# Attention with residual, then top-2 routed and shared expert feed-forward

A Trainium2 kernel in raw Bass, and a series of changes to it. Each change is traced through the code, then its result is given.

The kernel runs in blocks: `project` computes query and key projections, `attention` forms softmax weights, applies them to the normalised input, adds the residual and routes each token of a 128-token tile to two of eight experts, and `routed` and `shared` evaluate the expert layers. In each block the engines run their own `pipeline` calls; `pipeline` groups steps in pairs, issues short stretches of equal pairs straight and runs longer ones as a `Fori` loop. `Tile` carries a pair index and a parity, and most SBUF buffers exist once per parity. Inside a block engines are ordered by semaphores: `Count` expects `per` increments per tile above a primed lead, and `Loads` expects 16 per DMA on one semaphore per parity. In `attention` the PSUM tensor `t_ps` serves in turn for transposes, and `gate_ps` and `rank_ps` hold the eight-column gate and rank products.

## The inputs

The reference program's inputs, by name, type and shape:

~~~text
x: float32 [4, 1024, 1024]
ctx_1024: float32 [4, 1024, 512]
L0_xattn_Wq: float32 [128, 512]
L0_xattn_bq: float32 [128]
L0_xattn_Wk: float32 [128, 512]
L0_xattn_bk: float32 [128]
L0_ffn_gate_w: float32 [8, 1024]
L0_ffn_w1: float32 [8, 704, 1024]
L0_ffn_w2: float32 [8, 1024, 704]
L0_ffn_w3: float32 [8, 704, 1024]
L0_ffn_sw1: float32 [704, 1024]
L0_ffn_sw2: float32 [1024, 704]
L0_ffn_sw3: float32 [704, 1024]
L0_ffn_expert_bias: float32 [8]
~~~

## The kernel

This version passes the check below. Parts that the changes do not touch are left out, as marked.

~~~python
from contextlib import ExitStack
import numpy as np
import concourse.bass as bass
import concourse.mybir as mybir
from concourse.alu_op_type import AluOpType as ALU
F32 = mybir.dt.float32
F32R = mybir.dt.float32r
BF16 = mybir.dt.bfloat16
I32 = mybir.dt.int32
U32 = mybir.dt.uint32
ACT = mybir.ActivationFunctionType
AX = mybir.AxisListType.X
P = 128
B, L, D = 4, 1024, 1024
TOK = B * L
NT = TOK // P
C, DH = 512, 128
CC = C // P
DC = D // P
BT = L // P
E, HID = 8, 704
HALF = HID // 2
HC = -(-HID // P)
HTAIL = HID - (HC - 1) * P
TOPK = 2
REG = TOK + P
ET = TOPK * TOK // P + E - 1
IDLE = E - 1
GROWS = E * REG + IDLE * P
EPS = 1e-5
DMA_RING = 8192
GROUP = 512
class Count:
    def __init__(self, ctx, nc, name, per=1, first=0, lead=24):
        self.sem = ctx.enter_context(nc.semaphore(name))
        self.per, self.first, self.lead = per, first, lead
    def prime(self, eng):
        eng.sem_inc(self.sem, self.per * self.lead)
    def wait(self, eng, tile, k=None):
        k = self.per if k is None else k
        eng.wait_ge(self.sem, (tile - self.first + self.lead) * self.per + k)
    def inc(self, ins):
        ins.then_inc(self.sem, 1)
class Loads:
    def __init__(self, ctx, nc, name, n=1, first=0, lead=4):
        self.sems = [ctx.enter_context(nc.semaphore(f"{name}{p}")) for p in (0, 1)]
        self.n, self.first, self.lead = n, first // 2, lead
    def prime(self, eng):
        for s in self.sems:
            eng.sem_inc(s, 16 * self.n * self.lead)
    def wait(self, eng, tile):
        eng.wait_ge(self.sems[tile.par], (tile.half - self.first + 1 + self.lead) * 16 * self.n)
    def inc(self, ins, tile):
        ins.then_inc(self.sems[tile.par], 16)
class Tile:
    def __init__(self, half, par):
        self.half, self.par = half, par
        self.at = half * 2 + par
    def __add__(self, n):
        q, par = divmod(self.par + n, 2)
        return Tile(self.half + q, par)
    def __sub__(self, n):
        return self + (-n)
def settled(eng, spare):
    eng.sem_inc(spare, 1)
def pipeline(eng, stages, body, unroll=1):
    lo = min(a - o for o, a, b in stages.values())
    hi = max(b - o for o, a, b in stages.values())
    lo -= lo % 2
    shift = -lo // 2
    def on(s):
        return frozenset(n for n, (o, a, b) in stages.items() if a <= s + o < b)
    pairs = [(on(s), on(s + 1)) for s in range(lo, hi, 2)]
    at = 0
    while at < len(pairs):
        end = at
        while end < len(pairs) and pairs[end] == pairs[at]:
            end += 1
        def both(half):
            for par in (0, 1):
                if pairs[at][par]:
                    body(Tile(half - shift, par), pairs[at][par])
        if end - at < 2 * unroll:
            both(at)
            at += 1
        else:
            turns = (end - at) // unroll
            with eng.Fori(0, turns) as turn:
                for n in range(unroll):
                    both(turn * unroll + (at + n))
            at += turns * unroll
def build(nc, x, ctxt, wq, wk, bq, bk, gate_w, ebias, w13, w2, sw13, sw2, out):
    xt_d = nc.dram_tensor("xt_d", [NT, P, D], F32, kind="Internal").ap()
    x1_d = nc.dram_tensor("x1_d", [TOK, D], F32, kind="Internal").ap()
    rows_d = nc.dram_tensor("rows_d", [GROWS, D], BF16, kind="Internal").ap()
    y_d = nc.dram_tensor("y_d", [ET * P, D], BF16, kind="Internal").ap()
    q_d, k_d = (nc.dram_tensor(n, [NT, P, P], F32, kind="Internal").ap() for n in ("q_d", "k_d"))
    with ExitStack() as ctx:
        def keep(name, shape, dt):
            return ctx.enter_context(nc.sbuf_tensor(name, shape, dt))
        kept = {
            "ident_f": keep("ident_f", [P, P], F32),
            "ident_b": keep("ident_b", [P, P], BF16),
            "ones_b": keep("ones_b", [P, P], BF16),
            "dest_all": keep("dest_all", [P, NT, TOPK], F32),
            "before": keep("before", [P, P], BF16),
            "gw": keep("gw", [P, DC, E], F32),
            "eb": keep("eb", [P, E], F32),
            "index8": keep("index8", [P, E], F32),
# ... lines 110 to 113 left out
            "spare": ctx.enter_context(nc.semaphore("spare")),
            "seen": [keep(f"seen{p}", [P, E], BF16) for p in (0, 1)],
        }
        place = -(-nc.sbuf_base // 32) * 32
        att_l = keep("att_l", [P, 2 * BT, L], F32R)
        weights = ExpertWeights(nc, ctx, place, w13, w2)
        with ExitStack() as first:
            keys = [first.enter_context(nc.sbuf_tensor(n, [P, 2 * L], F32R)) for n in ("k_h", "k_l")]
            expd = first.enter_context(nc.sbuf_tensor("expd", [P, L], F32))
            qf = [first.enter_context(nc.sbuf_tensor(f"qf{p}", [P, P], F32)) for p in (0, 1)]
# ... lines 124 to 130 left out
class ExpertWeights:
    DMAS = 4
    def __init__(self, nc, ctx, place, w13, w2):
# ... lines 134 to 139 left out
        self.tail = ctx.enter_context(nc.sbuf_tensor("wd_tail", [HTAIL, 2, D], BF16))
        self.d_w = [ctx.enter_context(nc.semaphore(f"d_we{p}")) for p in (0, 1)]
    def load(self, eng, e):
        up, down, done = self.up[:, e % 2], self.down[:, e % 2], self.d_w[e % 2]
        for cs in (slice(0, DC // 2), slice(DC // 2, DC)):
            eng.dma_start(up[:, cs, :], self.w13[e][:, cs, :]).then_inc(done, 16)
        eng.dma_start(down, self.w2[e][0:(HC - 1) * P, :].rearrange("(c p) n -> p c n", p=P)).then_inc(done, 16)
        eng.dma_start(self.tail[:, e % 2, :], self.w2[e][(HC - 1) * P:HID, :]).then_inc(done, 16)
    def wait(self, eng, e):
        eng.wait_ge(self.d_w[e % 2], (e // 2 + 1) * 16 * self.DMAS)
class SharedWeights:
    def __init__(self, nc, ctx, place, sw13, sw2, xt_d):
        def sb(name, shape, dt):
            return ctx.enter_context(nc.sbuf_tensor(name, shape, dt))
# ... lines 154 to 188 left out
def project(nc, sems, kept, keys, qf, d_q, expd, ctxt, weights, biases, outs, gate_w, ebias, rows_d):
    with ExitStack() as ctx:
        def sb(name, shape, dt):
            return ctx.enter_context(nc.sbuf_tensor(name, shape, dt))
        def pair(name, shape, dt):
            return [sb(f"{name}{p}", shape, dt) for p in (0, 1)]
        NG = TOK // GROUP
# ... lines 196 to 201 left out
        acc = [ctx.enter_context(nc.psum_tensor(f"acc{p}", [P, 2, GROUP], F32)) for p in (0, 1)]
        zeros = sb("idle_zeros", [P, D], BF16)
        d_const = sems.enter_context(nc.semaphore("d_const"))
        d_idle = sems.enter_context(nc.semaphore("d_idle"))
        c_const = sems.enter_context(nc.semaphore("c_const"))
        d_first = sems.enter_context(nc.semaphore("d_first"))
        c_first = sems.enter_context(nc.semaphore("c_first"))
        d_w = sems.enter_context(nc.semaphore("d_w"))
        c_w = sems.enter_context(nc.semaphore("c_w"))
# ... lines 211 to 216 left out
        with nc.Block() as block:
# ... lines 218 to 241 left out
            def _(eng):
# ... lines 243 to 247 left out
                def step(now, on):
                    if "load" in on:
                        t = now + 3
                        a_hi.wait(eng, t.at - 2)
                        v_lo.wait(eng, t.at - 2)
                        d_c.inc(eng.dma_start(cf[t.par][:], ctxt[t.at]), t)
                    if "idle" in on:
                        eng.dma_start(kept["gw"][:], gate_w).then_inc(d_const, 16)
                        eng.dma_start(kept["eb"][:], ebias.broadcast_to([P, E])).then_inc(d_const, 16)
                        eng.wait_ge(c_const, 1)
                        for i in range(IDLE):
                            r = E * REG + i * P
                            eng.dma_start(rows_d[r:r + P, :], zeros[:]).then_inc(d_idle, 16)
                    if "first" in on:
                        for t in (0, 1):
                            d_res.wait(eng, Tile(0, t))
                        eng.dma_start(expd[:].rearrange("p (t n) -> p t n", n=P),
                                      outs[1][0:BT].rearrange("t p n -> p t n")).then_inc(d_first, 16)
                        for t in (0, 1):
                            d_q.inc(eng.dma_start(qf[t][:], outs[0][t]), Tile(0, t))
                    if "out" in on:
                        a_res.wait(eng, now.at)
                        for i in (0, 1):
                            d_res.inc(eng.dma_start(
                                outs[i][bass.ts(now.at, GROUP // P)].rearrange("t p n -> p t n"),
                                res[now.par][:, i].rearrange("p (t n) -> p t n", n=P)), now)
# ... lines 274 to 285 left out
                def step(now, on):
                    if "hi" in on:
                        t = now + 2
                        d_c.wait(eng, t)
                        p_acc.wait(eng, t.at - 2)
                        a_hi.inc(eng.copy(ch[t.par][:], cf[t.par][:]))
                    if "res" in on:
                        p_acc.wait(eng, now.at)
                        d_res.wait(eng, now - 2)
                        eng.activation(res[now.par][:, 0], acc[now.par][:, 0], ACT.Identity, bias=bias[:, 0:1])
                        a_res.inc(eng.activation(res[now.par][:, 1], acc[now.par][:, 1], ACT.Identity,
                                                 bias=bias[:, 1:2]))
                    if "first" in on:
                        eng.wait_ge(d_first, 16)
                        eng.copy(keys[0][:, 0:L], expd[:]).then_inc(c_first, 1)
# ... lines 301 to 306 left out
                def step(now, on):
                    if "first" in on:
                        eng.wait_ge(c_first, 1)
                        eng.tensor_tensor(keys[1][:, 0:L], expd[:], keys[0][:, 0:L].bitcast(F32),
                                          ALU.subtract).then_inc(c_first, 1)
                    a_hi.wait(eng, now.at)
                    v_lo.inc(eng.tensor_tensor(cl[now.par][:], cf[now.par][:], ch[now.par][:].bitcast(F32),
                                               ALU.subtract))
# ... lines 315 to 327 left out
                def step(now, on):
                    a_hi.wait(eng, now.at)
                    a_res.wait(eng, now.at - 2)
                    products(now, ((w_h, ch), (w_l, ch)), True)
                    v_lo.wait(eng, now.at)
                    ins = products(now, ((w_h, cl),), False)
                    p_acc.inc(ins)
                pipeline(eng, {"mm": (0, 0, NG)}, step)
def attention(nc, sems, kept, keys, qf, d_q, expd, att_l, weights, x, q_d, k_d, x1_d, xt_d, rows_d):
    with ExitStack() as ctx:
        def sb(name, shape, dt):
            return ctx.enter_context(nc.sbuf_tensor(name, shape, dt))
        def ps(name, shape, dt):
            return ctx.enter_context(nc.psum_tensor(name, shape, dt))
# ... lines 342 to 396 left out
        p_mm = count("p_mm")
        v_x1 = count("v_x1", per=4)
        v_x2 = count("v_x2")
        p_x2t = count("p_x2t")
        a_x2t = count("a_x2t")
        p_gate = count("p_gate")
        v_gcopy = count("v_gcopy")
        a_sig = count("a_sig")
        v_route = count("v_route", per=11)
        p_rank = count("p_rank")
        v_rcopy = count("v_rcopy")
        v_dest = count("v_dest", per=6)
        a_disp = count("a_disp")
        a_qh, a_kh = count("a_qh"), count("a_kh", first=BT)
        g_ql, g_kl = count("g_ql"), count("g_kl", first=BT)
        p_en = count("p_en")
        v_max = count("v_max")
        a_exp = count("a_exp")
        v_inv = count("v_inv")
        a_att = count("a_att")
        p_att = count("p_att")
        a_atth = count("a_atth")
        v_attl = count("v_attl")
        K_LEAD = 2 * BT + 2
        E_LEAD = BT + 2
        def energies(t, sums):
            return e_ps if sums or t.par == 0 else o_ps[1]
        def columns(half, t):
            return half[:, bass.ds(t.at & BT, BT), bass.ds((t.at & (BT - 1)) * P, P)]
        with nc.Block() as block:
            @block.sync
            def _(eng):
                for s in (d_x, d_xr, d_k):
                    s.prime(eng)
                def step(now, on):
                    if "st" in on:
                        t = now - 1
                        v_x1.wait(eng, t.at, 1)
                        d_x1.inc(eng.dma_start(x1_d[bass.ts(t.at, P), :], x1[:]), t)
                    if "st2" in on:
                        t = now - 2
                        a_x2t.wait(eng, t.at)
                        d_x2t.inc(eng.dma_start(xt_d[t.at], x2t[:].rearrange("p c n -> p (c n)")), t)
                    if "xr" in on:
                        t = now
                        v_x1.wait(eng, t.at - 1, 1)
                        d_xr.inc(eng.dma_start(xr[:], x[t.at]), t)
                    if "x" in on:
                        t = now + 3
                        v_xn.wait(eng, t.at - 2)
                        d_x.inc(eng.dma_start(xs[t.par][:], x[t.at]), t)
                    for name, off, dst, src, sem, hi, lo in (("k", K_LEAD + 1, kf, k_d, d_k, a_kh, g_kl),
                                                             ("q", E_LEAD + 2, qf, q_d, d_q, a_qh, g_ql)):
                        if name in on:
                            t = now + off
                            hi.wait(eng, t.at - 2)
                            lo.wait(eng, t.at - 2)
                            sem.inc(eng.dma_start(dst[t.par][:], src[t.at]), t)
                pipeline(eng, {"k": (K_LEAD + 1, BT, NT), "q": (E_LEAD + 2, 2, NT), "x": (3, 0, NT),
                               "xr": (0, 0, NT), "st": (-1, 0, NT), "st2": (-2, 0, NT)}, step)
                for t in (NT - 2, NT - 1):
                    d_x1.wait(eng, Tile(t // 2, t % 2))
                    d_x2t.wait(eng, Tile(t // 2, t % 2))
            @block.gpsimd
            def _(eng):
                for s in (*g_rstd, g_ql, g_kl):
                    s.prime(eng)
                def deviation(t, i):
                    (v_x1 if i else v_xstat).wait(eng, t.at)
                    (v_x2 if i else v_xn).wait(eng, t.at - 2)
                    g_rstd[i].inc(eng.tensor_tensor(ve[i][t.par][:], mv[i][t.par][:, 1:2], eps[:], ALU.add))
                    g_rstd[i].wait(eng, t.at, 1)
                    g_rstd[i].inc(eng.tensor_tensor(rstd[i][t.par][:], ve[i][t.par][:], half_neg[:],
                                                    ALU.pow))
                def step(now, on):
# ... lines 472 to 484 left out
                    if "weights" in on:
                        p_mm.wait(eng, now.at - 2)
                        weights.load(eng, 0)
                    if "k" in on:
# ... lines 489 to 502 left out
            def _(eng):
                for s in (a_xth, a_x2t, a_sig, a_disp, a_qh, a_kh, a_exp, a_att, a_atth):
                    s.prime(eng)
                def step(now, on):
# ... lines 507 to 511 left out
                    if "xt" in on:
                        t = now + 1
                        p_xt.wait(eng, t.at)
                        p_mm.wait(eng, t.at - 2)
                        a_xth.inc(eng.copy(xnt_h[t.par][:], t_ps[:]))
                    if "disp" in on:
# ... lines 518 to 525 left out
                    if "sm" in on:
                        t = now + E_LEAD - 1
                        v_max.wait(eng, t.at)
                        v_inv.wait(eng, t.at - 2)
                        a_att.wait(eng, t.at - 1)
                        a_exp.inc(eng.activation(expd[:], energies(t, "mm_last" in on)[:], ACT.Exp, bias=nmax[t.par][:],
                                                 accum_out=rsum[t.par][:]))
                    if "ta" in on:
                        t = now + E_LEAD - 2
                        p_att.wait(eng, t.at)
                        p_mm.wait(eng, t.at - BT - 1)
                        a_atth.inc(eng.copy(columns(att_h, t), t_ps[:].rearrange("p (c n) -> p c n", n=P)))
                    if "x2t" in on:
                        t = now - 1
                        p_x2t.wait(eng, t.at)
                        p_gate.wait(eng, t.at - 1)
                        d_x2t.wait(eng, t - 1)
                        a_x2t.inc(eng.copy(x2t[:], t_ps[:]))
                    if "sm" in on:
                        t = now + E_LEAD - 1
                        v_inv.wait(eng, t.at)
                        p_att.wait(eng, t.at - 1)
                        a_att.inc(eng.activation(att[:], expd[:], ACT.Copy, scale=rinv[t.par][:]))
                    if "k" in on:
                        t = now + K_LEAD
                        d_k.wait(eng, t)
                        p_en.wait(eng, t.at - BT - 1)
                        a_kh.inc(eng.copy(k_h[:, bass.ts(t.at & (2 * BT - 1), P)], kf[t.par][:]))
                    if "q" in on:
                        t = now + E_LEAD + 1
                        d_q.wait(eng, t)
                        p_en.wait(eng, t.at - 2)
                        a_qh.inc(eng.copy(q_h[t.par][:], qf[t.par][:]))
                pipeline(eng, {"k": (K_LEAD, BT, NT), "q": (E_LEAD + 1, 0, NT), "xt": (1, 0, NT),
                               "ta": (E_LEAD - 2, 0, NT), "sm": (E_LEAD - 1, 0, NT), "mm_last": (-1, 0, NT),
                               "sig": (-2, 0, NT), "x2t": (-1, 0, NT), "disp": (-3, 0, NT), "sent": (-4, 0, NT)}, step)
            @block.vector
            def _(eng):
                for s in (v_xstat, v_xn, v_xtl, v_x1, v_x2, v_gcopy, v_route, v_rcopy, v_dest,
                          v_max, v_inv, v_attl, d_x1, d_x2t):
                    s.prime(eng)
                def stats(src, i, t, counts, k0):
                    for h in (0, 1):
                        counts.inc(eng.bn_stats(bs[i][t.par][:, h, :], src[:, h * 512:(h + 1) * 512]))
                    counts.wait(eng, t.at, k0 + 2)
                    settled(eng, spare)
                    counts.inc(eng.bn_aggr(mv[i][t.par][:], bs[i][t.par][:].rearrange("p a b -> p (a b)")))
                def normalize(dst, src, i, t, counts):
                    counts.inc(eng.tensor_scalar(dst, src, mv[i][t.par][:, 0:1], rstd[i][t.par][:, 0:1],
                                                 ALU.subtract, ALU.mult))
                def step(now, on):
                    if "x1" in on:
                        t = now - 1
                        p_mm.wait(eng, t.at)
                        d_x1.wait(eng, t - 1)
                        g_rstd[1].wait(eng, t.at - 2, 1)
                        d_xr.wait(eng, t)
                        v_x1.inc(eng.tensor_tensor(x1[:], o_ps[t.par][:], xr[:], ALU.add))
                    if "gcopy" in on:
                        t = now - 2
                        p_gate.wait(eng, t.at)
                        if "rcopy" in on:
                            p_rank.wait(eng, t.at - 1)
                        a_sig.wait(eng, t.at - 2)
                        v_gcopy.inc(eng.tensor_copy(logit[t.par][:], gate_ps))
                    if "rcopy" in on:
                        t = now - 3
                        p_rank.wait(eng, t.at)
                        v_rcopy.inc(eng.tensor_copy(rank[t.par][:], rank_ps))
                    if "x1" in on:
                        t = now - 1
                        v_x1.wait(eng, t.at, 1)
                        stats(x1, 1, t, v_x1, 1)
                    if "xt" in on:
                        t = now + 1
                        a_xth.wait(eng, t.at)
                        v_xtl.inc(eng.tensor_tensor(xnt_l[t.par][:].rearrange("p c n -> p (c n)"), t_ps[:],
                                                    xnt_h[t.par][:].rearrange("p c n -> p (c n)").bitcast(F32),
                                                    ALU.subtract))
                    if "sm" in on:
                        t = now + E_LEAD - 1
                        p_en.wait(eng, t.at)
                        a_exp.wait(eng, t.at - 2)
                        v_max.inc(eng.tensor_reduce(nmax[t.par][:], energies(t, "mm_last" in on)[:], AX, ALU.max, negate=True))
                    if "x1" in on:
                        t = now - 1
                        g_rstd[1].wait(eng, t.at)
                        p_x2t.wait(eng, t.at - 2)
                        a_disp.wait(eng, t.at - 2)
                        normalize(x2[t.par][:], x1[:], 1, t, v_x2)
                    if "dest" in on:
                        t = now - 3
# ... lines 618 to 634 left out
                    if "sm" in on:
                        t = now + E_LEAD - 1
                        a_exp.wait(eng, t.at)
                        a_att.wait(eng, t.at - 2)
                        v_inv.inc(eng.reciprocal(rinv[t.par][:], rsum[t.par][:]))
                    if "ta" in on:
# ... lines 641 to 644 left out
                    if "xs" in on:
                        t = now + 2
                        d_x.wait(eng, t)
                        g_rstd[0].wait(eng, t.at - 2, 1)
                        stats(xs[t.par], 0, t, v_xstat, 0)
                    if "route" in on:
# ... lines 651 to 659 left out
                        a_disp.wait(eng, t.at - 2)
                        link(eng.tensor_scalar(score[p][:], sig_e[p][:], 1.0, None, ALU.add))
                        link(eng.reciprocal(score[p][:], score[p][:]))
                        link(eng.tensor_tensor(sel[p][:], score[p][:], eb[:], ALU.add))
                        settled(eng, spare)
                        link(eng.max(top[p][:], sel[p][:]))
                        settled(eng, spare)
                        link(eng.max_index(top_i[p][:], top[p][:], sel[p][:]))
                        link(eng.tensor_copy(top_e[p][:], top_i[p][:, 0:TOPK]))
                        for k in range(TOPK):
                            link(eng.tensor_scalar(one_hot[k][p][:], index8[:], top_e[p][:, k:k + 1], None,
                                                   ALU.is_equal))
                        p_rank.wait(eng, t.at - 2)
                        link(eng.tensor_tensor(mask[p][:], one_hot[0][p][:], one_hot[1][p][:], ALU.add))
                        for k in range(TOPK):
                            link(eng.tensor_tensor_reduce(junk[p][:, 0:E], one_hot[k][p][:], score[p][:], 1.0,
                                                          0.0, ALU.mult, ALU.add, wsc[p][:, k:k + 1]))
                    if "xn" in on:
                        t = now + 2
                        g_rstd[0].wait(eng, t.at)
                        p_xt.wait(eng, t.at - 1)
                        normalize(xn[:], xs[t.par][:], 0, t, v_xn)
                pipeline(eng, {"x1": (-1, 0, NT), "gcopy": (-2, 0, NT), "rcopy": (-3, 0, NT),
                               "xt": (1, 0, NT), "ta": (E_LEAD - 2, 0, NT),
                               "sm": (E_LEAD - 1, 0, NT), "mm_last": (-1, 0, NT), "xs": (2, 0, NT), "route": (-2, 0, NT),
                               "dest": (-3, 0, NT), "sent": (-5, 0, NT), "xn": (2, 0, NT)}, step)
            @block.tensor
            def _(eng):
                for s in (p_xt, p_mm, p_x2t, p_gate, p_rank, p_en, p_att):
                    s.prime(eng)
                def transposes(src):
                    for c in range(DC):
                        ins = eng.transpose(t_ps[:, c * P:(c + 1) * P], src[:, c * P:(c + 1) * P], ident_f[:])
                    return ins
                def sums(t, chunks):
                    parity = t.at & BT
                    for c in chunks:
                        for xt, at in ((xnt_h, att_h), (xnt_h, att_l), (xnt_l, att_h)):
                            for h in (0, 1):
                                ins = eng.matmul(o_ps[t.par][:, h * 512:(h + 1) * 512], xt[t.par][:, c, :],
                                                 at[:, parity + c, h * 512:(h + 1) * 512],
                                                 start=(c == 0 and xt is xnt_h and at is att_h),
                                                 stop=(c == DC - 1 and xt is xnt_l))
                    return ins
                def copied(now, on):
                    if "ta_last" in on:
                        v_attl.wait(eng, now.at + E_LEAD - 3)
                    if "x2t_last" in on:
                        v_gcopy.wait(eng, now.at - 2)
                    if "rank_last" in on:
                        v_rcopy.wait(eng, now.at - 3)
                def step(now, on):
# ... lines 712 to 716 left out
                    if "mm" in on:
                        t = now
                        v_xtl.wait(eng, t.at)
                        v_attl.wait(eng, t.at | (BT - 1))
                        v_x1.wait(eng, t.at - 2, 1)
                        sums(t, range(0, 3))
                    if "ta" in on:
                        t = now + E_LEAD - 2
                        a_att.wait(eng, t.at)
                        if "xt" in on:
                            v_xtl.wait(eng, now.at + 1)
# ... lines 728 to 730 left out
                    if "mm" in on:
                        sums(now, range(3, 6))
                    if "x2t" in on:
                        t = now - 1
                        v_x2.wait(eng, t.at)
                        if "ta" in on:
                            v_attl.wait(eng, now.at + E_LEAD - 2)
                        elif "xt" in on:
                            v_xtl.wait(eng, now.at + 1)
                        else:
                            copied(now, on)
                        p_x2t.inc(transposes(x2[t.par]))
                    if "mm" in on:
                        p_mm.inc(sums(now, range(6, DC)))
                    if "x2t" in on:
                        t = now - 1
                        a_x2t.wait(eng, t.at)
                        for c in range(DC):
                            ins = eng.matmul(gate_ps, x2t[:, c, :], gw[:, c, :], start=(c == 0),
                                             stop=(c == DC - 1))
                        p_gate.inc(ins)
                    if "rank" in on:
                        t = now - 2
                        v_route.wait(eng, t.at)
                        v_dest.wait(eng, t.at - 1, 1)
                        if "x2t" in on:
                            a_x2t.wait(eng, t.at + 1)
                        else:
                            copied(now, on)
                        eng.matmul(rank_ps, before[:], mask[t.par][:], start=True, stop=False)
                        p_rank.inc(eng.matmul(rank_ps, ones_b[:], seen[t.par][:], start=False, stop=True))
                    if "en" in on:
                        t = now + E_LEAD
                        g_ql.wait(eng, t.at)
                        g_kl.wait(eng, t.at | (BT - 1))
                        a_exp.wait(eng, t.at - 1 if "mm" in on else t.at - 2)
                        to = energies(t, "mm" in on)
                        base = (t.at & BT) * P
                        for q, k in ((q_h, k_h), (q_h, k_l), (q_l, k_h)):
                            for h in (0, 1):
                                ins = eng.matmul(to[:, h * 512:(h + 1) * 512], q[t.par][:],
                                                 k[:, bass.ds(base + h * 512, 512)],
                                                 start=(q is q_h and k is k_h), stop=(q is q_l))
                        p_en.inc(ins)
                pipeline(eng, {"xt": (1, 0, NT), "mm": (0, 0, NT), "ta": (E_LEAD - 2, 0, NT),
                               "ta_last": (E_LEAD - 3, 0, NT), "x2t": (-1, 0, NT), "x2t_last": (-2, 0, NT),
                               "rank": (-2, 0, NT), "rank_last": (-3, 0, NT),
                               "en": (E_LEAD, 0, NT)}, step)
def plan(nc, sems, ctx, kept, cnt, table, rows_d):
    def sb(name, shape, dt):
        return ctx.enter_context(nc.sbuf_tensor(name, shape, dt))
# ... lines 782 to 790 left out
    slot = [sb(f"slot{p}", [P, NT * TOPK], F32) for p in (0, 1)]
    index = sb("index", [1, ET], F32)
    past = sb("past", [1, ET, E], F32)
    past_tiles = sb("past_tiles", [1, ET, E], F32)
    expert, first, offset, start = (sb(n, [1, ET], F32) for n in ("expert", "first", "offset", "start"))
    s_pool = sems.enter_context(nc.semaphore("s_pool"))
    s_cnt = sems.enter_context(nc.semaphore("s_cnt"))
    s_v = sems.enter_context(nc.semaphore("s_v"))
    s_tail = sems.enter_context(nc.semaphore("s_tail"))
# ... lines 800 to 809 left out
        def link(ins):
            nonlocal n
            n += 1
            ins.then_inc(s_v, 1)
            eng.wait_ge(s_v, n)
# ... lines 815 to 852 left out
    TABLE = 5 + E - 1 + 9
# ... lines 854 to 856 left out
def routed(nc, sems, kept, weights, ahead, rows_d, y_d):
    with ExitStack() as ctx:
        def sb(name, shape, dt):
            return ctx.enter_context(nc.sbuf_tensor(name, shape, dt))
# ... lines 861 to 873 left out
        up_ps = ctx.enter_context(nc.psum_tensor("up_ps", [P, 4, 512], F32))
        down_ps = ctx.enter_context(nc.psum_tensor("down_ps", [P, D], F32))
        gt_ps = ctx.enter_context(nc.psum_tensor("gt_ps", [P, DC, P], BF16))
        ht_ps = ctx.enter_context(nc.psum_tensor("ht_ps", [P, DC, P], BF16))
        steps = plan(nc, sems, ctx, kept, down_ps[:, 0:E], table, rows_d)
        g_w = sems.enter_context(nc.semaphore("g_w"))
# ... lines 880 to 890 left out
        with nc.Block() as block:
# ... lines 892 to 911 left out
                def step(now, on):
                    if "g" in on:
                        t = now + 3
                        p_gt.wait(eng, t.at - 2)
                        settled(eng, kept["spare"])
                        row = eng.value_load(table[0:1, 0, bass.ds(t.at, 1)], min_val=0, max_val=GROWS - P)
                        d_g.inc(eng.dma_start(g[t.par][:], rows_d[bass.ds(row, P), :]), t)
                    if "y" in on:
                        t = now - 1
                        a_y.wait(eng, t.at)
                        v_y.wait(eng, t.at)
                        d_y.inc(eng.dma_start(y_d[bass.ts(t.at, P), :], y[t.par][:]), t)
                    if "raw" in on:
                        ahead.load(eng, now - 6)
# ... lines 926 to 935 left out
                def step(now, on):
                    if "gt" in on:
                        t = now + 1
                        p_gt.wait(eng, t.at)
                        p_up.wait(eng, t.at - 2)
                        a_gt.inc(eng.copy(gt[t.par][:], gt_ps[:]))
                    if "up" in on:
                        t = now
                        p_up.wait(eng, t.at)
                        for i in (0, 1):
                            v_h.wait(eng, t.at - 1, i + 1)
                            a_sil.inc(eng.activation(sil[:, i * HALF:(i + 1) * HALF], up_ps[:, i, 0:HALF], ACT.Silu))
                    if "y" in on:
                        t = now - 1
                        p_dn.wait(eng, t.at)
                        d_y.wait(eng, t - 2)
                        a_y.inc(eng.copy(y[t.par][:, 0:512], down_ps[:, 0:512]))
                    if "wh" in on:
                        ahead.high(eng, now - 8)
# ... lines 955 to 960 left out
                def step(now, on):
                    if "ht" in on:
                        t = now - 1
                        p_ht.wait(eng, t.at)
                        p_dn.wait(eng, t.at - 2)
                        v_ht.inc(eng.tensor_copy(ht[t.par][:, 0:HC - 1, :], ht_ps[:, 0:HC - 1, :]))
                        v_ht.inc(eng.tensor_copy(ht[t.par][0:HTAIL, HC - 1, :], ht_ps[0:HTAIL, HC - 1, :]))
                    if "up" in on:
                        t = now
                        p_ht.wait(eng, t.at - 2)
                        for i in (0, 1):
                            a_sil.wait(eng, t.at, i + 1)
                            v_h.inc(eng.tensor_tensor(h[t.par][:, i * HALF:(i + 1) * HALF],
                                                      sil[:, i * HALF:(i + 1) * HALF], up_ps[:, 2 + i, 0:HALF],
                                                      ALU.mult))
                    if "y" in on:
                        t = now - 1
                        p_dn.wait(eng, t.at)
                        d_y.wait(eng, t - 2)
                        v_y.inc(eng.tensor_copy(y[t.par][:, 512:], down_ps[:, 512:]))
                    if "wl" in on:
                        ahead.low(eng, now - 8)
                pipeline(eng, {"ht": (-1, 0, ET), "up": (0, 0, ET), "y": (-1, 0, ET), "wl": (-8, 0, DC)}, step)
            @block.tensor
            def _(eng):
# ... lines 986 to 989 left out
                def step(now, on):
# ... lines 991 to 997 left out
                    if "up" in on:
# ... lines 999 to 1004 left out
                        for c in range(DC):
                            for i in range(4):
                                ins = eng.matmul(up_ps[:, i, 0:HALF], gt[t.par][:, c, :],
                                                 wu[:, buf, c, i * HALF:(i + 1) * HALF], start=c == 0,
                                                 stop=c == DC - 1)
                        p_up.inc(ins)
                    if "dn" in on:
                        t = now - 1
                        expert = eng.value_load(table[0:1, 1, bass.ds(t.at, 1)], min_val=0, max_val=E - 1)
# ... lines 1014 to 1020 left out
                                w = wd[:, buf, c] if c < HC - 1 else wd_tail[:, buf]
                                ins = eng.matmul(down_ps[:, i * 512:(i + 1) * 512], ht[t.par][0:k, c, :],
                                                 w[:, i * 512:(i + 1) * 512], start=c == 0, stop=c == HC - 1)
                        p_dn.inc(ins)
                    if "up" in on:
                        t = now
                        v_h.wait(eng, t.at)
                        v_ht.wait(eng, t.at - 1)
                        for c in range(HC):
                            k = P if c < HC - 1 else HTAIL
                            ins = eng.transpose(ht_ps[0:k, c, :], h[t.par][:, c * P:c * P + k], ident_b[:])
                        p_ht.inc(ins)
                pipeline(eng, {"gt": (1, 0, ET), "up": (0, 0, ET), "dn": (-1, 0, ET)}, step, unroll=3)
def shared(nc, sems, kept, ahead, x1_d, y_d, out):
    with ExitStack() as ctx:
        def sb(name, shape, dt):
            return ctx.enter_context(nc.sbuf_tensor(name, shape, dt))
        def pair(name, shape, dt):
            return [sb(f"{name}{p}", shape, dt) for p in (0, 1)]
        def count(name, **kw):
            return Count(sems, nc, name, **kw)
        ident_f, slot_all = kept["ident_f"], kept["slot_all"]
        wu_h, wu_l, xt_f, d_xt = ahead.up_h, ahead.up_l, ahead.xt, ahead.d_xt
        wd_h, wd_l = ahead.down_h, ahead.down_l
        x1 = pair("sx1", [P, D], F32)
        xt_h, xt_l = ahead.xt_h, ahead.xt_l
        sil = sb("ssil", [P, HID], F32)
# ... lines 1048 to 1052 left out
        up_ps = ctx.enter_context(nc.psum_tensor("sup_ps", [P, 4, 512], F32))
        down_ps = ctx.enter_context(nc.psum_tensor("sdown_ps", [P, D], F32))
        t_ps = ctx.enter_context(nc.psum_tensor("st_ps", [P, D], F32))
        d_x1 = Loads(sems, nc, "d_sx1")
        d_yr = Loads(sems, nc, "d_yr", n=TOPK, lead=0)
        d_o = Loads(sems, nc, "d_o")
# ... lines 1059 to 1068 left out
        with nc.Block() as block:
# ... lines 1070 to 1072 left out
                def step(now, on):
                    if "xt" in on:
                        t = now + 3
                        v_xt.wait(eng, t.at - 2)
                        ahead.load_rows(eng, t)
                    if "x1" in on:
                        t = now + 1
                        v_o.wait(eng, t.at - 2)
                        settled(eng, kept["spare"])
                        d_x1.inc(eng.dma_start(x1[t.par][:], x1_d[bass.ts(t.at, P), :]), t)
                    if "wd" in on:
                        for n in down_chunks[2:]:
                            ahead.load(eng, n)
                    if "o" in on:
                        t = now - 1
                        v_o.wait(eng, t.at)
                        d_o.inc(eng.dma_start(out[t.at], o[:]), t)
# ... lines 1090 to 1093 left out
            def _(eng):
                def step(now, on):
                    t = now
                    v_idx.wait(eng, t.at)
                    v_o.wait(eng, t.at - 1)
                    for k in range(TOPK):
                        settled(eng, kept["spare"])
                        d_yr.inc(eng.indirect_dma_start(
                            yr[k][:], None, y_d, bass.IndirectOffsetOnAxis(ap=idx[k][t.par][:, 0:1], axis=0)), t)
                pipeline(eng, {"y": (0, 0, NT)}, step)
# ... lines 1104 to 1107 left out
                def step(now, on):
                    if "xt" in on:
                        t = now + 1
                        d_xt.wait(eng, t)
                        p_up.wait(eng, t.at - 2)
                        a_xt.inc(eng.copy(xt_h[t.par][:], xt_f[t.par][:]))
                    if "wd" in on:
                        for n in down_chunks:
                            ahead.high(eng, n)
                    if "up" in on:
                        t = now
                        p_up.wait(eng, t.at)
                        for i in (0, 1):
                            v_h.wait(eng, t.at - 1, 1 + 2 * i)
                            a_sil.inc(eng.activation(sil[:, i * HALF:(i + 1) * HALF], up_ps[:, i, 0:HALF], ACT.Silu))
                        p_ht.wait(eng, t.at)
                        p_dn.wait(eng, t.at - 1)
                        a_ht.inc(eng.copy(ht_h[:, 0:HC - 1, :], t_ps[:, 0:(HC - 1) * P]))
                        a_ht.inc(eng.copy(ht_h[:, HC - 1, :], t_ps[:, (HC - 1) * P:HC * P]))
                pipeline(eng, {"xt": (1, 0, NT), "wd": (0, 0, 1), "up": (0, 0, NT)}, step)
            @block.vector
            def _(eng):
                for s in (v_idx, v_xt, v_h, v_ht, v_o, d_o):
                    s.prime(eng)
                def step(now, on):
# ... lines 1133 to 1164 left out
                    if "o" in on:
# ... lines 1166 to 1172 left out
                        v_o.wait(eng, t.at, 2)
                        d_x1.wait(eng, t)
                        v_o.inc(eng.tensor_tensor(o[:], o[:], x1[t.par][:], ALU.add))
                pipeline(eng, {"idx": (0, 0, NT), "sent": (-2, 0, NT), "xt": (1, 0, NT),
                               "wd": (0, 0, 1), "o": (-1, 0, NT), "up": (0, 0, NT)}, step)
            @block.tensor
            def _(eng):
                for s in (p_up, p_ht, p_dn):
                    s.prime(eng)
                def up(t):
                    for c in range(DC):
                        for x, w in ((xt_h, wu_h), (xt_h, wu_l), (xt_l, wu_h)):
# ... lines 1185 to 1219 left out
def layout(a, chunk=P):
    return np.ascontiguousarray(a.reshape(-1, chunk, a.shape[-1]).transpose(1, 0, 2))
def kernel(x, ctx_1024, L0_xattn_Wq, L0_xattn_bq, L0_xattn_Wk, L0_xattn_bk, L0_ffn_gate_w, L0_ffn_w1, L0_ffn_w2,
# ... lines 1223 to 1240 left out
    for name, a in inputs.items():
        args.append(nc.dram_tensor(f"in_{name}", a.shape, mybir.dt.from_np(a.dtype), kind="ExternalInput").ap())
    out = nc.dram_tensor("out", [NT, P, D], F32, kind="ExternalOutput").ap()
# ... lines 1244 to 1247 left out
~~~

## The check

Each version is built for the chip and then run in the instruction-level simulator with its race detector on. The run must end, and the outputs must be finite and agree with the reference within bounds. A version can fail by a data race (a PSUM bank conflict among them), a semaphore race, a deadlock, NaN or inf, wrong values, a read of memory that it has not written, or a refusal by the build. The simulator fills memory that was never written with NaN and refuses most reads of bytes that still belong to an earlier tile.

## Change 1, to the kernel above

~~~diff
--- before.py
+++ after.py
@@ -63,7 +63,7 @@
         return self + (-n)
 def settled(eng, spare):
     eng.sem_inc(spare, 1)
-def pipeline(eng, stages, body, unroll=1):
+def pipeline(eng, stages, body):
     lo = min(a - o for o, a, b in stages.values())
     hi = max(b - o for o, a, b in stages.values())
     lo -= lo % 2
@@ -80,15 +80,12 @@
             for par in (0, 1):
                 if pairs[at][par]:
                     body(Tile(half - shift, par), pairs[at][par])
-        if end - at < 2 * unroll:
+        if end - at == 1:
             both(at)
-            at += 1
         else:
-            turns = (end - at) // unroll
-            with eng.Fori(0, turns) as turn:
-                for n in range(unroll):
-                    both(turn * unroll + (at + n))
-            at += turns * unroll
+            with eng.Fori(at, end) as half:
+                both(half)
+        at = end
 def build(nc, x, ctxt, wq, wk, bq, bk, gate_w, ebias, w13, w2, sw13, sw2, out):
     xt_d = nc.dram_tensor("xt_d", [NT, P, D], F32, kind="Internal").ap()
     x1_d = nc.dram_tensor("x1_d", [TOK, D], F32, kind="Internal").ap()
@@ -584,8 +581,6 @@
                     if "gcopy" in on:
                         t = now - 2
                         p_gate.wait(eng, t.at)
-                        if "rcopy" in on:
-                            p_rank.wait(eng, t.at - 1)
                         a_sig.wait(eng, t.at - 2)
                         v_gcopy.inc(eng.tensor_copy(logit[t.par][:], gate_ps))
                     if "rcopy" in on:
@@ -742,13 +737,6 @@
                         p_x2t.inc(transposes(x2[t.par]))
                     if "mm" in on:
                         p_mm.inc(sums(now, range(6, DC)))
-                    if "x2t" in on:
-                        t = now - 1
-                        a_x2t.wait(eng, t.at)
-                        for c in range(DC):
-                            ins = eng.matmul(gate_ps, x2t[:, c, :], gw[:, c, :], start=(c == 0),
-                                             stop=(c == DC - 1))
-                        p_gate.inc(ins)
                     if "rank" in on:
                         t = now - 2
                         v_route.wait(eng, t.at)
@@ -759,6 +747,13 @@
                             copied(now, on)
                         eng.matmul(rank_ps, before[:], mask[t.par][:], start=True, stop=False)
                         p_rank.inc(eng.matmul(rank_ps, ones_b[:], seen[t.par][:], start=False, stop=True))
+                    if "x2t" in on:
+                        t = now - 1
+                        a_x2t.wait(eng, t.at)
+                        for c in range(DC):
+                            ins = eng.matmul(gate_ps, x2t[:, c, :], gw[:, c, :], start=(c == 0),
+                                             stop=(c == DC - 1))
+                        p_gate.inc(ins)
                     if "en" in on:
                         t = now + E_LEAD
                         g_ql.wait(eng, t.at)
@@ -1030,7 +1025,7 @@
                             k = P if c < HC - 1 else HTAIL
                             ins = eng.transpose(ht_ps[0:k, c, :], h[t.par][:, c * P:c * P + k], ident_b[:])
                         p_ht.inc(ins)
-                pipeline(eng, {"gt": (1, 0, ET), "up": (0, 0, ET), "dn": (-1, 0, ET)}, step, unroll=3)
+                pipeline(eng, {"gt": (1, 0, ET), "up": (0, 0, ET), "dn": (-1, 0, ET)}, step)
 def shared(nc, sems, kept, ahead, x1_d, y_d, out):
     with ExitStack() as ctx:
         def sb(name, shape, dt):
~~~

The change drops `unroll` from `pipeline` and loops with `Fori(at, end)`, removes the vector engine's `p_rank` wait before the `gate_ps` copy, and issues the gate matmuls after the rank matmuls. Two things are to be checked: whether the remaining waits keep TensorE writes to `rank_ps` and `gate_ps` clear of the copies that read them, and whether `Fori(at, end)` gives `both` every pair exactly once.

Tensor turn s now issues the rank matmuls of tile s-2 and then the gate matmuls of tile s-1, whose last one carries `p_gate.inc(ins)`. The Trainium skill, page "TensorE: Matmul & The Clock Gate", states that matmuls start and complete in program order. Vector step s+1 copies `gate_ps` for tile s-1 after `p_gate.wait(eng, t.at)`, so the rank matmuls of that turn have finished too, and the `rank_ps` copy follows in the same step.

In the other direction, the rank matmuls of turn s wait on `v_route` for tile s-2. Its 11 increments come from vector step s, behind both copies in a strict FIFO queue. The gate matmuls follow the rank matmuls. Step s itself needs gate tile s-2, from turn s-1, so no circle forms.

In the tensor engine's loop of `routed`, `pairs` has 37 entries: 0, 1 and 36 stand alone and go through `both(at)`. Entries 2 to 35 are equal, and `Fori(2, 36)` passes each index once. `at = end` follows the loop, so `both` reads the run's own `pairs[at]`.

Verdict: it passes the check.

Result: the version passed the check.

## Change 2, to the kernel above

~~~diff
--- before.py
+++ after.py
@@ -584,8 +584,6 @@
                     if "gcopy" in on:
                         t = now - 2
                         p_gate.wait(eng, t.at)
-                        if "rcopy" in on:
-                            p_rank.wait(eng, t.at - 1)
                         a_sig.wait(eng, t.at - 2)
                         v_gcopy.inc(eng.tensor_copy(logit[t.par][:], gate_ps))
                     if "rcopy" in on:
~~~

The change removes the vector engine's wait on `p_rank` for tile `t.at - 1` before it copies `gate_ps` into `logit`. Two things are to be checked: whether the `p_gate` and `a_sig` waits alone keep that copy clear of the preceding tile's `rank_ps` matmuls, and whether the `p_rank` wait under `"rcopy"` suffices for every read of `rank_ps`.

Tensor turn s-1 issues the gate matmuls of tile s-2 with `p_gate.inc(ins)`, then the rank matmuls of tile s-3 with `p_rank.inc`. Vector step s copies `gate_ps` for tile s-2. `p_gate.wait(eng, t.at)` reaches the last gate matmul, `p_mm` an earlier point of that turn, and `a_sig` concerns tile s-4. The rank matmuls wait for `v_route` of tile s-3, made in vector step s-1, so they can run exactly while step s starts.

Two `o_ps` tensors, `e_ps` and `t_ps`, each of two 512-column halves, fill the eight banks. `gate_ps` and `rank_ps` are views inside `t_ps`, and `copied` waits for their readers before `t_ps` is reused. The gate copy reads no rank column; the removed wait kept rank writes out of its bank. The Trainium skill, page "PSUM — Partial Sum Buffer", says that a TensorE write and a VectorE read in one bank and quadrant collide even on disjoint columns.

`p_rank.wait(eng, t.at)` under `"rcopy"` names that same rank tile and protects the `rank_ps` copy, but it stands behind the gate copy. From step 3, the first with both, the bank is raced.

Verdict: it fails with a data race.

Result: the version failed with a data race.

~~~text
PsumBankConflict: PSUM bank conflict (core 0): DVE READ(t_ps) and the earlier PE WRITE(t_ps) both use PSUM bank 6, partitions 0-31, and nothing orders them: the earlier instruction is PE instruction #562 and engine DVE is only synchronized with PE instructions through #560. Two engines may not access one 2048-byte PSUM bank within the same 32-partition quadrant at the same time, reads included and whether or not their bytes overlap (here partitions 0-127 on PE and 0-127 on DVE): the bank is one single-ported RAM per partition and the hardware does not arbitrate. On trn2 the NEFF runs to completion and NRT reports TRAINIUM_NC_ERROR_TYPE_PSUM_COLLISION (NRT_EXEC_COMPLETED_WITH_ERR, code 1004), a colliding read can return corrupted data and a colliding Activation or DVE write is mostly dropped; measured for every pairing of a PE write, an Activation read or write and a DVE read or write in one block, clean across quadrants and across banks. Order the two with a semaphore wait, or put them on different banks. (neuron-cc's scheduler fences such pairs, in a pass concourse does not run; Tile serializes the accesses to each PSUM bank.)
[cut]
~~~

## Change 3, on top of change 1

~~~diff
--- before.py
+++ after.py
@@ -423,7 +423,7 @@
         with nc.Block() as block:
             @block.sync
             def _(eng):
-                for s in (d_x, d_xr, d_k):
+                for s in (d_x, d_xr, d_q, d_k):
                     s.prime(eng)
                 def step(now, on):
                     if "st" in on:
@@ -449,7 +449,7 @@
                             hi.wait(eng, t.at - 2)
                             lo.wait(eng, t.at - 2)
                             sem.inc(eng.dma_start(dst[t.par][:], src[t.at]), t)
-                pipeline(eng, {"k": (K_LEAD + 1, BT, NT), "q": (E_LEAD + 2, 2, NT), "x": (3, 0, NT),
+                pipeline(eng, {"k": (K_LEAD + 1, BT, NT), "q": (E_LEAD + 2, 0, NT), "x": (3, 0, NT),
                                "xr": (0, 0, NT), "st": (-1, 0, NT), "st2": (-2, 0, NT)}, step)
                 for t in (NT - 2, NT - 1):
                     d_x1.wait(eng, Tile(t // 2, t % 2))
@@ -571,13 +571,6 @@
                     counts.inc(eng.tensor_scalar(dst, src, mv[i][t.par][:, 0:1], rstd[i][t.par][:, 0:1],
                                                  ALU.subtract, ALU.mult))
                 def step(now, on):
-                    if "x1" in on:
-                        t = now - 1
-                        p_mm.wait(eng, t.at)
-                        d_x1.wait(eng, t - 1)
-                        g_rstd[1].wait(eng, t.at - 2, 1)
-                        d_xr.wait(eng, t)
-                        v_x1.inc(eng.tensor_tensor(x1[:], o_ps[t.par][:], xr[:], ALU.add))
                     if "gcopy" in on:
                         t = now - 2
                         p_gate.wait(eng, t.at)
~~~

The change primes `d_q` in the sync block of `attention`, starts its `"q"` loads at tile 0, and removes the vector block that adds `o_ps` and `xr` into `x1`. Two things are to be checked: whether `d_q` reaches each awaited value only after the matching load into `qf` has landed, and whether `x1` is written and `v_x1` rises by four for every tile.

`project` already loads tiles 0 and 1 with `d_q.inc(eng.dma_start(qf[t][:], outs[0][t]), Tile(0, t))`. In the version it starts from, the first load into `qf[0]` in `attention` is tile 2, which waits on `a_qh` for tile 0. The scalar engine's `d_q.wait(eng, t)` for tile 0 thus passes on the `project` load alone.

Now sync step -12 loads tile 0 into `qf[0]` again; its `a_qh` and `g_ql` waits name tile -2 and pass on priming. Scalar step -11 finds its `d_q` value already reached and `p_en` primed, so `eng.copy(q_h[t.par][:], qf[t.par][:])` reads `qf[0]` while the DMA writes it. The Trainium skill, page "DMA: Bandwidth & Descriptors", lets only a DMA's full increment prove its data landed. The surplus 16 and the added `prime` also release later tiles' copies before their loads.

`v_x1` has `per=4`: the add, two `bn_stats`, one `bn_aggr`. Without the add `x1` stays unwritten, and in vector step 1 `v_x1.wait(eng, t.at, 1)` stalls the queue that holds the remaining three. The `qf[0]` race comes twelve steps earlier.

Verdict: it fails with a data race.

Result: the version failed with a data race.

~~~text
RaceCondition: Single-core race (core 0)
READ(qf0) without proper synchronization with prior op WRITE(qf0) that updates d_q0 to 160, but this READ only waited on d_q0 >= 80. The prior op is SDMA packets on HWDGE queue of SP (qSPDynamicHW) engines 0,1,2,3,4,5,6,7,8,9,10,11,12,13,14,15 (#40 on engine 0).
Prior Instruction I-361 :  SP DMACopy wait:S[g_ql]>=23 out=[dt.float32@qf0_set:[[128, 128], [1, 128]]] in=[dt.float32@q_d_set:[[128, 128], [1, 128]]] queue=qSPDynamicHW mode=Copy oob_is_err=True cce_op=AluOpType.bypass single_packet=False ant_dge_precooked=True  update:S[d_q0]+=16
Current Instruction I-1699 : ACT TensorCopy wait:S[p_en]>=23 out=[dt.float32r@q_h0_set:[[128, 128], [1, 128]]] in=[dt.float32@qf0_set:[[128, 128], [1, 128]]]  update:S[a_qh]++1
~~~

## Change 4, on top of change 1

~~~diff
--- before.py
+++ after.py
@@ -63,7 +63,7 @@
         return self + (-n)
 def settled(eng, spare):
     eng.sem_inc(spare, 1)
-def pipeline(eng, stages, body):
+def pipeline(eng, stages, body, unroll=1):
     lo = min(a - o for o, a, b in stages.values())
     hi = max(b - o for o, a, b in stages.values())
     lo -= lo % 2
@@ -581,6 +581,8 @@
                     if "gcopy" in on:
                         t = now - 2
                         p_gate.wait(eng, t.at)
+                        if "rcopy" in on:
+                            p_rank.wait(eng, t.at - 1)
                         a_sig.wait(eng, t.at - 2)
                         v_gcopy.inc(eng.tensor_copy(logit[t.par][:], gate_ps))
                     if "rcopy" in on:
@@ -737,6 +739,13 @@
                         p_x2t.inc(transposes(x2[t.par]))
                     if "mm" in on:
                         p_mm.inc(sums(now, range(6, DC)))
+                    if "x2t" in on:
+                        t = now - 1
+                        a_x2t.wait(eng, t.at)
+                        for c in range(DC):
+                            ins = eng.matmul(gate_ps, x2t[:, c, :], gw[:, c, :], start=(c == 0),
+                                             stop=(c == DC - 1))
+                        p_gate.inc(ins)
                     if "rank" in on:
                         t = now - 2
                         v_route.wait(eng, t.at)
@@ -747,13 +756,6 @@
                             copied(now, on)
                         eng.matmul(rank_ps, before[:], mask[t.par][:], start=True, stop=False)
                         p_rank.inc(eng.matmul(rank_ps, ones_b[:], seen[t.par][:], start=False, stop=True))
-                    if "x2t" in on:
-                        t = now - 1
-                        a_x2t.wait(eng, t.at)
-                        for c in range(DC):
-                            ins = eng.matmul(gate_ps, x2t[:, c, :], gw[:, c, :], start=(c == 0),
-                                             stop=(c == DC - 1))
-                        p_gate.inc(ins)
                     if "en" in on:
                         t = now + E_LEAD
                         g_ql.wait(eng, t.at)
@@ -1025,7 +1027,7 @@
                             k = P if c < HC - 1 else HTAIL
                             ins = eng.transpose(ht_ps[0:k, c, :], h[t.par][:, c * P:c * P + k], ident_b[:])
                         p_ht.inc(ins)
-                pipeline(eng, {"gt": (1, 0, ET), "up": (0, 0, ET), "dn": (-1, 0, ET)}, step)
+                pipeline(eng, {"gt": (1, 0, ET), "up": (0, 0, ET), "dn": (-1, 0, ET)}, step, unroll=3)
 def shared(nc, sems, kept, ahead, x1_d, y_d, out):
     with ExitStack() as ctx:
         def sb(name, shape, dt):
~~~

The change gives `pipeline` an `unroll` parameter and passes 3 in `routed`, restores the `p_rank` wait before the `gate_ps` copy, and issues the gate matmuls before the rank matmuls. Two things are to be checked: whether the `p_rank` wait orders that copy against the `rank_ps` matmuls without a circular wait, and whether the `Fori(at, end)` loop covers every pair of `routed` under that argument.

Tensor turn s-1 issues gate tile s-2 and then rank tile s-3. Vector step s copies `gate_ps` for tile s-2 after `p_gate.wait(eng, t.at)` and `p_rank.wait(eng, t.at - 1)`, which is tile s-3. TensorE matmuls complete in program order, so both products have landed. The rank matmuls of turn s-1 need `v_route` of s-3 and `v_dest` of s-4 from vector step s-1, and `a_x2t` of s-2 from scalar step s-1. All precede vector step s, so no circle closes. In step 2 `"rcopy"` is off, and turn 1 has no rank matmul.

The next gate matmuls wait on `a_x2t` for tile s-1. Its transposes waited in turn s for `v_attl`, `v_xtl` or `copied`, whose vector increments stand behind both copies of step s, or are the copies' own.

`pipeline` accepts `unroll` but its body never reads it, so the 3 from `routed` changes no trip. Of the 37 entries of `pairs`, 0, 1 and 36 run through `both(at)`, and `Fori(at, end)` with at 2 and end 36 takes the 34 equal ones once each.

Verdict: it passes the check.

Result: the version passed the check.
